# A change to a kernel

A Trainium2 kernel in raw Bass for eight cores. Each change is traced through the code before it is run; then its result is given, and at the end why.

## The inputs

From the reference program:

~~~python
kernel_name = 'mk_decoder_postln_d1_seqx_r4_13d3c4'
~~~

The reference program's inputs, by name, type and shape, before any split over the cores:

~~~text
x: float32 [4, 1024, 256]
ctx_1024: float32 [4, 154, 256]
L0_attn_A_log: float32 [64]
L0_attn_B: float32 [64, 256]
L0_attn_C: float32 [256, 64]
L0_attn_D: float32 [256]
L0_attn_delta: float32 [256]
L0_attn_gamma: float32 [256]
L0_attn_beta: float32 [256]
L0_attn_freq_align: float32 [256]
L0_attn_reward: float32 [256]
L0_xattn_Wq: float32 [256, 256]
L0_xattn_Wkv: float32 [256, 512]
L0_xattn_Wout: float32 [256, 256]
L0_xattn_bout: float32 [256]
L0_ffn_w1_w: float32 [1024, 256]
L0_ffn_w1_s: float32 [1024]
L0_ffn_w2_w: float32 [1024, 256]
L0_ffn_w2_s: float32 [1024]
L0_ffn_h1_w: float32 [1024, 1024]
L0_ffn_h1_s: float32 [1024]
L0_ffn_h2_w: float32 [1024, 1024]
L0_ffn_h2_s: float32 [1024]
L0_ffn_w3_w: float32 [256, 1024]
L0_ffn_w3_s: float32 [256]
~~~

## The kernel

This version passes the check below. Parts that the changes do not touch are left out, as marked.

~~~python
import numpy as np
from collections import namedtuple
from contextlib import ExitStack
import concourse.bass as bass
from concourse import mybir
ALU = mybir.AluOpType
ACT = mybir.ActivationFunctionType
AX_X = mybir.AxisListType.X
F32 = mybir.dt.float32
F32R = mybir.dt.float32r
BF16 = mybir.dt.bfloat16
I32 = mybir.dt.int32
# ... lines 13 to 15 left out
B, L, D = 4, 1024, 256
# ... lines 17 to 20 left out
NS = 64
HD = D // 2
M = 154
H, DH = 16, 16
# ... lines 25 to 27 left out
KP = 1184
KT = 10
CK = KP - L
KE = CK + L // 2
TAIL_PAD = CK - P
TAIL = KEYS - P * (KT - 1)
# ... lines 34 to 58 left out
TR = 16 * len(TERMS)
# ... lines 60 to 67 left out
class Area:
# ... lines 69 to 77 left out
    def split(self, name, shape):
        high = self.take(name + "_high", [P] + shape, F32R)
        first = self.next
        low = self.take(name + "_low", [P] + shape, F32R)
        return high, low, Area(self.nc, first).take(name + "_raw", [P] + shape)
def dtype_size(dtype):
    return 2 if dtype == BF16 else 4
def split_low(eng, high, low, raw):
    return eng.tensor_tensor(low, raw, high.bitcast(F32), ALU.subtract)
def convolution(nc, m, a, sem):
    C, QT = 32, 4
    CD = D // QT
    BANKS = 4
# ... lines 91 to 192 left out
    def times_c(v, r):
        bank = P_BANK[r]
        sums = m.ps[:, bank:bank + 2, :].rearrange("p b (t s d) -> p s d (b t)", t=NT // 2, s=2)
        for s in range(2):
            c = cta[:, CD * s:CD * s + CD].unsqueeze(2).to_broadcast([P, CD, NT])
            last = v.tensor_tensor(CP[:, r, s], sums[:, s], c, ALU.mult)
# ... lines 199 to 204 left out
    def sync(sp):
# ... lines 206 to 221 left out
        for rows, first in zip(m.K, (0, CK)):
            for o in range(MASKED, MR):
                sp.dma_start(rows[o:o + 1, :, :], m.one_rows[:, first:first + rows.shape[2]]).then_inc(m.one_ld, 16)
    def gpsimd(gp):
# ... lines 226 to 241 left out
        gp.memset(m.c[2][:, :, M:CK], 0.0).then_inc(pool, 1)
# ... lines 243 to 259 left out
        gp.memset(m.one_rows[:, M:CK], 0.0).then_inc(m.ones, 1)
# ... lines 261 to 268 left out
            to = m.select[:, 0, part, :, DH * t:DH * (t + run)].rearrange("p h (r d) -> p h r d", r=run)
            gp.tensor_copy(to, heads.unsqueeze(2).to_broadcast([P, HG, run, DH])).then_inc(m.sel_rd, 1)
        for t, run in TERM_RUNS:
            for part in range(run):
                gp.tensor_copy(m.select[:, 1, part, :, DH * (t + part):DH * (t + part + 1)], heads).then_inc(m.sel_rd, 1)
        gp.wait_ge(w_ld, 64)
        raw = m.c[2]
        gp.tensor_copy(raw[:, :, CK:].rearrange("p k (r n) -> p k r n", r=HG - 1),
                       raw[:, :, P:CK].unsqueeze(2).to_broadcast([P, 2, HG - 1, TAIL_PAD])).then_inc(pool, 1)
        for n, (high, low, raw) in enumerate((m.w, m.c)):
            gp.wait_ge(w_hi, n + 1)
            split_low(gp, high[:, :, :], low[:, :, :], raw[:, :, :]).then_inc(m.wsp, 2)
        gp.wait_ge(m.y_ad, 4)
        for rows, name, cols, first, to, n in ((m.K[0], "key_mask_rows", KP, L, 0, CK), (m.K[0], "key_mask_rows", KP, 0, CK, KE - CK),
                                               (m.K[1], "key_mask_rows", KP, KE - CK, 0, KP - KE), (m.Q, "tile_rows", OWN, 0, 0, OWN)):
            src = bass.AP(a[name].tensor, first, [[cols, NO], [0, H], [1, n]])
            gp.dma_start(rows[TR:MASKED, :, to:to + n], src).then_inc(m.fixed_ld, 16)
    def scalar(act):
        for g in range(QT):
            act.dma_start(dg[C * g:C * g + C, :, :],
                          a["conv_rows"][:, CD * g:CD * g + CD].partition_broadcast(C)).then_inc(dg_ld, 16)
        act.wait_ge(par, 16)
        act.activation(e_col[:, :], column(A_COL), ACT.Exp).then_inc(a_dn, 1)
        act.activation(e_row[:, :], column(A_ROW, NS), ACT.Exp).then_inc(a_dn, 1)
        act.wait_ge(io, 4)
        act.wait_ge(v_dn, 2)
        act.activation(window[:, 0:C], down_row[:, :], ACT.Exp, scale=z_col[:, 0:1]).then_inc(a_dn, 1)
        for r in range(QT):
            rows = slice(C * r, C * r + C)
            act.activation(prev[rows, :], z_row[rows, :], ACT.Exp, scale=to_end[rows, r:r + 1]).then_inc(a_dn, 1)
        act.activation(whole[:, :], up_row[:, C - 1:P - 1:C], ACT.Exp, scale=z_col[:, 0:1]).then_inc(a_dn, 1)
        act.activation(decay[:, :], column(OWN_LAG, 3), ACT.Exp, scale=z_col[:, 0:1]).then_inc(a_dn, 1)
        act.activation(carried[:, :], up_row[:, 0:C], ACT.Exp, scale=z_col[:, 0:1]).then_inc(a_dn, 1)
        for r in range(QT):
            act.wait_ge(xc_mm, r + 1)
            act.activation(XC[:, :, NT * r:NT * r + NT], m.ps[:, XC_BANK + r, :].rearrange("p (t d) -> p d t", t=NT),
                           ACT.Copy).then_inc(xc_cp, 1)
        act.wait_ge(sp_dn, 3)
        tile_sums, states = CP[:, QT - 1], SR[:, 0]
        for o, col in ((0, SECOND), (1, FIRST)):
            act.activation(states[:, :, :, o::2], tile_sums[:, :, :, 1 - o::2], ACT.Copy,
                           scale=column(col)).then_inc(sx, 1)
        act.wait_ge(s1_mm, 1)
        to, of = by_chunk(slice(0, 2))
        act.activation(to, of, ACT.Copy).then_inc(s1_cp, 1)
        act.wait_ge(w_ld, 64)
        for n, (high, low, raw) in enumerate((m.w, m.c)):
            if n:
                act.wait_ge(pool, 18)
            act.activation(high[:, :, :], raw[:, :, :], ACT.Copy).then_inc(w_hi, 1)
        for b in (1, 3):
            to, of = conv_out(b)
            act.wait_ge(y_mm, b + 1)
            act.activation(to, of, ACT.Copy).then_inc(y_ac, 1)
        act.wait_ge(pool, 3)
        act.activation(table[:, :], m.eps[:, 0:1], ACT.Sqrt)
        act.wait_ge(m.wo_ld, 32)
        act.activation(m.wo[0][:, :, :], m.wo[2][:, :, :], ACT.Copy).then_inc(w_hi, 1)
        def deviation(r, g):
            sl = slice(GT * g, GT * g + GT)
            act.wait_ge(ln_v[r], GT * g + GT)
            act.activation(sd[:, r, sl], mv[:, r, sl, 1], ACT.Sqrt, bias=m.eps[:, 0:1]).then_inc(ln_s[r], 1)
        def normalise(g):
            act.wait_ge(sh_rd, g + 1)
            for t in range(GT * g, GT * g + GT):
                act.activation(m.x1[:, t, :], Y[:, t, :], ACT.Identity,
                               scale=rs[:, 1, t:t + 1], bias=shift[:, t:t + 1]).then_inc(x1_rd, 1)
        def high(i):
            kt, tg = i % 2, i // 2
            act.wait_ge(tr, i + 1)
            act.activation(m.x1h[:, kt, 512 * tg:512 * tg + 512], m.ps[:, i, :], ACT.Copy).then_inc(tr_h, 1)
# ... lines 340 to 352 stand in the diff
        v.wait_ge(a_dn, 2)
        v.tensor_scalar(z_col[:, :], e_col[:, :], column(DELTA), -1.0, ALU.mult, ALU.mult).then_inc(v_dn, 1)
        v.tensor_scalar(z_row[:, :], e_row[:, :], column(DELTA), -1.0, ALU.mult, ALU.mult).then_inc(v_dn, 1)
        v.tensor_tensor(cta[:, :], column(C_COLS, HD), column(FA_COLS, HD), ALU.mult).then_inc(v_dn, 1)
        v.wait_ge(pool, 4)
        v.tensor_reduce(same[:, :], m.ident[:, :].rearrange("p (g l) -> p l g", g=QT), AX_X, ALU.add).then_inc(v_dn, 1)
        v.wait_ge(dg_ld, 16 * QT)
        v.tensor_tensor(dfa[:, :], dg[:, D_ROW, :], dg[:, FA_ROW, :], ALU.mult).then_inc(v_dn, 1)
        for o, col in ((0, FIRST), (1, SECOND)):
            v.tensor_scalar(reward2[:, :, o], dg[:, REWARD, :], column(col), None, ALU.mult).then_inc(rw, 1)
        v.wait_ge(v_dn, 5)
        v.tensor_tensor(DD[:, :, :], same[:, :].unsqueeze(1).to_broadcast([P, CD, C]),
                        dfa[:, :].unsqueeze(2).to_broadcast([P, CD, C]), ALU.mult).then_inc(v_dn, 1)
        v.wait_ge(v_dn, 6)
        per = C // BANKS
        for n, bank in enumerate(TZ_BANKS):
            v.wait_ge(tz_mm, min(n, 2) + 1)
            ls = slice(per * bank, per * bank + per)
            v.tensor_tensor(TZ[:, :, ls], m.ps[:, bank, :].rearrange("p (l d) -> p d l", l=per), DD[:, :, ls],
                            ALU.add).then_inc(tz_cp, 1)
        own, other, pair = (decay[:, i:i + 1] for i in range(3))
        def step(out, state, by, add):
            return v.scalar_tensor_tensor(out.rearrange("p s d t -> p (s d t)"), state.rearrange("p s d t -> p (s d t)"),
                                          by, add.rearrange("p s d t -> p (s d t)"), ALU.mult, ALU.add)
        for r in range(2):
            v.wait_ge(part_mm, r + 1)
            times_c(v, r).then_inc(part_rd, 1)
        v.wait_ge(a_dn, 10)
        v.wait_ge(part_rd, 2)
        step(CP[:, 1], CP[:, 0], whole[:, 0:1], CP[:, 1]).then_inc(sp_dn, 1)
        for r in range(2, QT):
            v.wait_ge(part_mm, r + 1)
            times_c(v, r).then_inc(part_rd, 1)
            v.wait_ge(part_rd, r + 1)
            v.wait_ge(sp_dn, r - 1)
            step(CP[:, r], CP[:, r - 1], whole[:, 0:1], CP[:, r]).then_inc(sp_dn, 1)
        v.wait_ge(sp_dn, 3)
        pairs = "p s d j -> p (s d) j"
        ce, r0, rj, cs = (x.rearrange(pairs) for x in (CP[:, QT - 1], R0[:, :, :, :], R[:, :, :, :], SR[:, 0]))
        v.tensor_scalar(r0, ce[:, :, 0::2], other, None, ALU.mult).then_inc(sv, 1)
        v.wait_ge(sv, 1)
        v.scalar_tensor_tensor(rj, ce[:, :, 1::2], own, r0, ALU.mult, ALU.add).then_inc(sv, 1)
        for j in range(1, 3):
            v.wait_ge(sv, 1 + j)
            v.scalar_tensor_tensor(rj[:, :, j], rj[:, :, j - 1], pair, rj[:, :, j], ALU.mult, ALU.add).then_inc(sv, 1)
        v.wait_ge(sv, 4)
        v.wait_ge(sx, 2)
        for o, by in ((0, own), (1, other)):
            v.scalar_tensor_tensor(cs[:, :, 2 + o::2], rj[:, :, 0:3], by, cs[:, :, 2 + o::2], ALU.mult,
                                   ALU.add).then_inc(cs_rd, 1)
        v.wait_ge(cs_rd, 2)
        for r in range(1, QT):
            step(SR[:, r], SR[:, 0], whole[:, r - 1:r], CP[:, r - 1]).then_inc(cs_rd, 1)
        v.wait_ge(s1_mm, 1)
        to, of = by_chunk(slice(2, BANKS))
        v.tensor_copy(to, of).then_inc(s1_cp, 1)
        v.wait_ge(ln_ld, 16)
        v.wait_ge(x_ld, 16)
        v.tensor_tensor(XB[:, :, :], X[:, :, :], ln_rows[:, 1, :].unsqueeze(1).to_broadcast([P, NT, D]),
                        ALU.add).then_inc(xb_rd, 1)
        for b in (0, 2):
            to, of = conv_out(b)
            v.wait_ge(y_mm, b + 1)
            v.tensor_copy(to, of).then_inc(y_ad, 2)
        v.wait_ge(y_ad, BANKS)
        v.wait_ge(y_ac, 2)
        def statistics(r, g):
            for t in range(GT * g, GT * g + GT):
                v.bn_stats(stats[:, r, t, :], Y[:, t, :]).then_inc(st_rd[r], 1)
            for t in range(GT * g, GT * g + GT):
# ... lines 423 to 457 left out
    def tensor(pe):
# ... lines 459 to 466 left out
        for i in range(C):
            for g in range(QT):
                h = g // 2
                l = (i + C // BANKS * h) % C
                half, first = slice(NS * h, NS * h + NS), CD * (l % (C // BANKS))
                mm = nc.tensor.matmul(m.ps[C * g:C * g + C, l // (C // BANKS), first:first + CD],
                                      window[half, C - 1 - l:2 * C - 1 - l], cta[half, CD * (g % 2):CD * (g % 2) + CD],
# ... lines 474 to 481 left out
                                      X[rows, :, CD * g:CD * g + CD], start=True, stop=True, tile_position=(C * r, C * g))
            mm.then_inc(xc_mm, 1)
        def part_sums(first):
            for h, tg in ((0, 0), (1, 1), (0, 1), (1, 0)):
                for r in range(first, first + 2):
                    rows = slice(C * r, C * r + C)
                    mm = nc.tensor.matmul(m.ps[NS * h:NS * h + NS, P_BANK[r] + tg, :], prev[rows, :],
                                          X[rows, 4 * tg:4 * tg + 4, HD * h:HD * h + HD], start=True, stop=True,
                                          tile_position=(C * r, NS * h))
                    if (h, tg) == (1, 0):
                        mm.then_inc(part_mm, 1)
        pe.wait_ge(a_dn, 7)
        pe.wait_ge(tz_cp, BANKS)
        part_sums(0)
        pe.wait_ge(xc_cp, QT)
        part_sums(2)
        pe.wait_ge(part_rd, 2)
        for i in range(CD):
            for g in range(QT):
                d, rows = (i + DB * g) % CD, slice(C * g, C * g + C)
                mm = nc.tensor.matmul(m.ps[rows, d // DB, C * (d % DB):C * (d % DB) + C], TZ[rows, d, :], XC[rows, d, :],
                                      start=True, stop=True, tile_position=(C * g, C * g))
        mm.then_inc(s1_mm, 1)
        pe.wait_ge(cs_rd, 2)
        pe.wait_ge(part_rd, 4)
        pe.wait_ge(a_dn, 10)
        for r in range(QT):
            pe.wait_ge(cs_rd, 2 + r)
            for g in (0, 2, 1, 3):
                half = slice(NS * (g // 2), NS * (g // 2) + NS)
                mm = nc.tensor.matmul(m.ps[C * r:C * r + C, Y_BANK + g, :], carried[half, :],
                                      SR[half, r, g % 2].rearrange("p d t -> p (d t)"),
                                      start=True, stop=False, skip_group_check=True, tile_position=(NS * (g // 2), C * r))
        mm.then_inc(carry, 1)
        pe.wait_ge(carry, 1)
        pe.wait_ge(s1_cp, 2)
        pe.wait_ge(rw, 2)
        for g in range(QT):
            row = C * g
            nc.tensor.matmul(m.ps[0:C, Y_BANK + g, :].rearrange("p (d t) -> p d t", t=NT)[:, :, 0:2],
                             m.ident[row:row + 1, row:row + C], reward2[row:row + 1, :, :],
                             start=False, stop=False, skip_group_check=True, tile_position=(row, 0))
        for r in range(QT):
            for g in range(QT):
                rows = slice(C * g, C * g + C)
                mm = nc.tensor.matmul(m.ps[C * r:C * r + C, Y_BANK + g, :], m.ident[rows, rows],
                                      S1[rows, :, NT * r:NT * r + NT], start=False, stop=True,
                                      skip_group_check=True, tile_position=(C * g, C * r))
                if r == QT - 1:
                    mm.then_inc(y_mm, 1)
    def keep_busy(pe, count):
        for _ in range(count):
            nc.tensor.matmul(m.ps[:, 3, :], m.ident_bf[:, :], m.mask[:, 0:512], start=True, stop=True)
    def transposes(pe, tg):
        pe.wait_ge(pool, 9)
        pe.wait_ge(x1_rd, 4 * tg + 4)
        for i in range(2 * tg, 2 * tg + 2):
            kt = i % 2
            for j in range(4):
                mm = nc.tensor.transpose(m.ps[:, i, P * j:P * j + P],
                                         m.x1[:, 4 * tg + j, P * kt:P * kt + P], m.ident[:, :])
            mm.then_inc(tr, 1)
    m.pool, m.w_hi = pool, w_hi
    m.y_ac = y_ac
    return dict(sync=sync, gpsimd=gpsimd, scalar=scalar, vector=vector, tensor=tensor, transposes=transposes, keep_busy=keep_busy)
def projections(nc, m, a, sem):
    big = Area(nc, m.arena)
    parts = big.take("parts", [P, 8, 3, 512], BF16)
    Unit = namedtuple("Unit", "kind mt first cols slot bank")
    c0, k0, qa0 = Unit("c", 0, 0, CK, 0, 4), Unit("k", 0, 0, 512, 1, 4), Unit("q", 0, 0, 256, 2, 5)
    c1, k1, qa1 = Unit("c", 1, 0, CK, 3, 5), Unit("k", 1, 0, 512, 4, 0), Unit("q", 1, 0, 256, 5, 1)
# ... lines 553 to 560 stand in the diff
    s1 = sem("part1_taken_off")
    p2 = sem("part2_ready")
    s2 = sem("part2_taken_off")
    p3 = sem("part3_ready")
    wr = [sem(f"parts_written_{n}") for n in range(6)]
    def done(unit, order):
        return order.index(unit) + 1
    def part(unit, i):
        return parts[:, unit.slot, i, unit.first % 512:unit.first % 512 + unit.cols]
    def bank(unit):
        return m.ps[:, unit.bank, 0:unit.cols]
    def scale(unit):
        return DH ** -0.5 if unit.kind == "q" else 1.0
    turns = [("v", NT), ("v", NT + 1), ("v", 0), ("v", 1), ("c", 0), ("k", 0), ("qa", 0), ("c", 1), ("k", 1), ("qa", 1)]
    turns += [(kind, h) for h in (2, 3) for kind in ("c", "k", "qa")]
    turns += [(kind, h) for h in range(2) for kind in ("qb", "kl")]
    turns += [(kind, h) for h in range(2, HG) for kind in ("qb", "kl")] + [("v", t) for t in range(2, NT)]
    turn_mm = sem("turn_done")
    turn_cp = sem("turn_copied")
    m.turn_cp, m.turns = turn_cp, len(turns)
    m.p3, m.parts_by_pe = p3, len(BY_PE)
    m.writes = list(zip(wr, (32, 16, 16, 32, 16, 16)))
    m.pool_steps = 14 + HG
    def turn_bank(n):
        return 6 + n % 2
    def sync(sp):
        def write(dram, k0, unit, cols, n):
            sp.dma_start(dram[unit.mt].rearrange("t p l -> p t l")[:, :, k0:k0 + cols],
                         parts[:, unit.slot, :, 0:cols]).then_inc(wr[n], 16)
        def load_keys(g, half, n, count):
            sp.wait_ge(wr[n], 16 * count)
            rows, dram = m.K[half], m.k_dram[half]
            cols = rows.shape[2]
            for part, (t, run) in enumerate(TERM_RUNS):
                source = (g // 2 * 3 + part) * P * cols + HG * (g % 2) * cols
                src = bass.AP(dram.tensor, source, [[0, run], [H // 2 * cols, DH], [1, HG * cols]])
                sp.dma_start(rows[DH * t:DH * (t + run), HG * g:HG * g + HG, :], src).then_inc(m.qk_ld[g - 1], 16)
        def load_queries(g, n):
            sp.wait_ge(wr[n], 16)
            for t, run in TERM_RUNS:
                to = m.Q[DH * t:DH * (t + run), HG * g:HG * g + HG, :]
                src = bass.AP(m.q_dram.tensor, g // 2 * 3 * P * OWN + HG * (g % 2) * OWN,
                              [[H // 2 * OWN, DH * run], [OWN, HG], [1, OWN]])
                sp.dma_start(to, src).then_inc(m.qk_ld[g - 1], 16)
        sp.wait_ge(p3, done(c0, BY_PE))
        write(m.k_dram[0], 0, c0, CK, 0)
# ... lines 607 to 629 stand in the diff
        gp.wait_ge(m.w_hi, 3)
        split_low(gp, m.wo[0][:, :, :], m.wo[1][:, :, :], m.wo[2][:, :, :]).then_inc(m.wosp, 2)
    def first_part(act, unit):
        act.wait_ge(qk_mm, done(unit, PROJECTED))
        act.activation(part(unit, 0), bank(unit), ACT.Copy, scale=scale(unit)).then_inc(p1, 1)
    def second_part(act, unit):
        act.wait_ge(s1, done(unit, BY_PE))
        act.activation(part(unit, 1), bank(unit), ACT.Copy, scale=scale(unit)).then_inc(p2, 1)
    def third_part(act, unit):
        act.wait_ge(s2, done(unit, BY_PE))
        act.activation(part(unit, 2), bank(unit), ACT.Copy, scale=scale(unit)).then_inc(p3, 1)
    def turn_copy(act, n):
        kind, i = turns[n]
        b = turn_bank(n)
        act.wait_ge(turn_mm, n + 1)
        if kind == "v" and i <= NT:
            copy = act.activation(m.V[:, i, :, 0:DH], m.ps[:, b, 0:D].rearrange("p (h d) -> p h d", h=H), ACT.Copy)
        elif kind == "v":
            act.wait_ge(m.pool, m.pool_steps)
            for h in range(HG):
                copy = act.activation(m.VT[32 * h:32 * h + TAIL, :, 32 * h:32 * h + DH],
                                      m.ps[32 * h:32 * h + TAIL, b, 0:D].rearrange("p (g h d) -> p h g d", g=NG, h=HG)[:, h],
                                      ACT.Copy)
        else:
            rows, first, cols = {"c": (m.K[0], 0, CK), "k": (m.K[0], CK, 512), "kl": (m.K[1], 0, 512),
                                 "qa": (m.Q, 0, 256), "qb": (m.Q, 256, 256)}[kind]
            copy = act.activation(rows[0:TR, i, first:first + cols], m.ps[0:TR, b, 0:cols], ACT.Copy)
        copy.then_inc(turn_cp, 1)
    def context_parts(act, i):
        (first_part, second_part, third_part)[i](act, c0)
        (first_part, second_part, third_part)[i](act, c1)
# ... lines 661 to 666 stand in the diff
        turn_copy(act, 6)
        turn_copy(act, 7)
        first_part(act, qb0)
        first_part(act, kl0)
        turn_copy(act, 8)
        turn_copy(act, 9)
        second_part(act, qb0)
        second_part(act, kl0)
        for n in range(10, 13):
            turn_copy(act, n)
        third_part(act, qb0)
        third_part(act, kl0)
        for n in range(13, 20):
            turn_copy(act, n)
        first_part(act, k1)
# ... lines 682 to 693 stand in the diff
            turn_copy(act, n)
        second_part(act, qb1)
        second_part(act, kl1)
        for n in range(26, 28):
            turn_copy(act, n)
        third_part(act, qb1)
        third_part(act, kl1)
    def moving(unit, kt):
        if unit.kind == "q":
            j = unit.first // P
            return [x[:, kt, :].rearrange("p (j o l) -> p j o l", o=2, l=P)[:, j:j + 2, 0, :] for x in (m.x1h, m.x1l)]
        return [x[:, kt, unit.first:unit.first + unit.cols] for x in ((ch, cl) if unit.kind == "c" else (m.x1h, m.x1l))]
    def project(pe, unit):
        w0 = (0 if unit.kind == "q" else D) + P * unit.mt
        for kt in range(2):
            xh, xl = moving(unit, kt)
            for i, (wt, xt) in enumerate(((wh, xl), (wl, xh), (wh, xh))):
                mm = nc.tensor.matmul(bank(unit), wt[:, kt, w0:w0 + P], xt, start=(kt == 0 and i == 0),
                                      stop=(kt == 1 and i == 2))
        mm.then_inc(qk_mm, 1)
    def take_off(pe, unit, i):
        pe.wait_ge((p1, p2)[i], done(unit, CAST))
        nc.tensor.matmul(bank(unit), m.minus[:, int(unit.kind == "q"), :], part(unit, i), start=False, stop=True,
                         skip_group_check=True).then_inc((s1, s2)[i], 1)
    def value_tile(b, t):
        high, low = (w[:, :, 2 * D:3 * D] for w in (wh, wl))
        x, c = ((m.x1h, m.x1l), slice(P * t, P * t + P)) if t < NT else ((ch, cl), slice(0, P) if t == NT else slice(P, None))
        for i, (kt, wt, xt) in enumerate((kt, wt, xt) for kt in range(2)
                                         for wt, xt in ((high, x[1]), (low, x[0]), (high, x[0]))):
            mm = nc.tensor.matmul(m.ps[:, b, 0:D], xt[:, kt, c], wt[:, kt, :], start=(i == 0), stop=(i == 5))
        return mm
    def select(pe, b, kind, h):
        unit = {"c": c0, "k": k0, "qa": qa0, "qb": qb0, "kl": kl0}[kind]
        pe.wait_ge(p3, done(unit, BY_PE))
        for i in range(3):
            mm = nc.tensor.matmul(m.ps[0:TR, b, 0:unit.cols], m.select[:, int(unit.kind == "q"), i, h, :], part(unit, i),
                                  start=(i == 0), stop=(i == 2))
        return mm
    def turn(pe, first, last):
        for n in range(first, last):
            kind, i = turns[n]
            if n >= 2:
                pe.wait_ge(turn_cp, n - 1)
            (value_tile(turn_bank(n), i) if kind == "v" else select(pe, turn_bank(n), kind, i)).then_inc(turn_mm, 1)
    m.turn, m.take_off, m.k1, m.qa1, m.qb1, m.kl1, m.qb0, m.kl0 = turn, take_off, k1, qa1, qb1, kl1, qb0, kl0
    def context(pe):
        pe.wait_ge(m.wsp, 4)
        pe.wait_ge(m.y_ad, 4)
        pe.wait_ge(m.y_ac, 2)
        project(pe, c0)
        project(pe, c1)
        turn(pe, 0, 2)
        pe.wait_ge(m.ones, NO + 5)
        for i in range(2):
            take_off(pe, c0, i)
            take_off(pe, c1, i)
    def first_half(pe):
        pe.wait_ge(m.tr_l, 2)
        pe.wait_ge(p3, done(c1, BY_PE))
        project(pe, k0)
        project(pe, qa0)
        turn(pe, 2, 4)
        for unit in (k0, qa0):
            take_off(pe, unit, 0)
        project(pe, k1)
        project(pe, qa1)
# ... lines 760 to 767 stand in the diff
        turn(pe, 8, 10)
    def last_units(pe):
        pe.wait_ge(p3, done(qa1, BY_PE))
        project(pe, qb1)
        project(pe, kl1)
    m.last_units = last_units
    return dict(sync=sync, gpsimd=gpsimd, scalar=scalar, context=context, first_half=first_half, second_half=second_half)
def score_plan():
    own = [(kt, P, P * (kt // 2)) for kt in range(NT)]
    return own[0:6] + [(NT, P, 0), (NT + 1, TAIL, 0)] + own[6:]
def key_column(kt):
    return CK + P * kt if kt < NT else P * (kt - NT)
def keys(m, rows, head, first, n):
    tile = m.K[first // KE]
    first -= KE * (first // KE)
    return tile[0:rows, head, first:first + n]
def max_plan():
    units = []
    for h in range(HG):
        units += [(h, [(0, 0, CK, 256), (256, 0, 0, M)], slice(0, 1), 0, 1, 256 + M, 256),
                  (h, [(0, 1, CK, 512)], slice(1, 2), 0, 1, 512, 0),
                  (h, [(0, 2, CK, 512)], slice(2, 3), 0, 1, 512, None),
                  (h, [(0, 2, CK + 512, 256), (256, 2, 0, M)], slice(2, 3), 1, 1, 256 + M, 256),
                  (h, [(0, 3, CK, 512)], slice(3, 4), 0, 1, 512, None),
                  (h, [(0, 3, CK + 512, 512)], slice(3, 4), 1, 1, 512, 0),
                  (h, [(0, 1, 0, M), (M, 3, 0, M)], slice(1, 4, 2), 2, 2, M, None)]
    return units
def attention(nc, m, a, sem):
    RPS = 3
    AHEAD = 2
    Q, V, VT, mxp = m.Q, m.V, m.VT, m.mxp
    area = Area(nc, m.attention_work)
    OT = area.take("out_transposed", [P, 512])
    rc = area.take("denominator_inverse", [P, NO, HG])
    negm = area.take("minus_max", [P, HG * NO])
    rst = area.take("minus_max_rest", [P, HG * NO])
    M3 = area.take("minus_max_parts", [P, 3, HG * NO], BF16)
    MT = area.take("minus_max_rows", [3 * HG * NO, P], BF16)
    m.low_bits = area.take("low_halves", [P, len(WEIGHT_PIECES)])
    m.scales = area.take("ffn_scales", [P, len(SCALED), 8])
    m.late_work = area.next
    PR = area.take("probabilities", [P, RPS, 2, 2, 512])
    masked = [m.x1[:, t, :].bitcast(BF16) for t in (1, 3)]
    assert area.next <= m.end
    m.weights = {}
    weights = Area(nc, m.arena)
    for name, kts, cols in WEIGHTS:
        first = weights.next
        rounded = weights.take(name + "_rounded", [P, kts, cols], F32R)
        m.weights[name] = (rounded, Area(nc, first).take(name + "_raw", [P, kts, cols]))
    done_heads = Area(nc, m.K_address)
    m.oh = done_heads.take("attention_t_high", [P, 2, OWN], F32R)
    m.ol = done_heads.take("attention_t_low", [P, 2, OWN], F32R)
    m.ol_end = done_heads.next
    mr = [sem(f"max_rows_loaded_{n}") for n in range(NG)]
    rows_mm = sem("first_max_rows_turned")
    nat = sem("max_scores_done")
    red = sem("max_bank_read")
    mx = sem("max_chain")
    mt_tr = sem("max_rows_transposed")
    mt_rd = sem("max_rows_ready")
    s_mm = sem("score_pair_done")
    e_dn = sem("exp_pair_done")
    k_dn = sem("pair_masked")
    p_dn = sem("pv_step_done")
    o_cp = sem("pv_bank_read")
    ot_tr = sem("out_transposed_back")
    r_dn = sem("inverse_ready")
    o_rd = sem("out_ready")
    turn = sem("waits_carried")
# ... lines 838 to 913 left out
    def scalar(act):
# ... lines 915 to 917 left out
        for n in range(28, 30):
            m.turn_copy(act, n)
# ... lines 920 to 1070 left out
    def tensor(pe):
        def unit(n, u):
# ... lines 1073 to 1076 left out
            for col, i, k0, kn in pieces:
                mm = nc.tensor.matmul(m.ps[:, bank, col:col + kn], Q[0:MASKED, HG * n + h, P * i:P * i + P],
                                      keys(m, MASKED, HG * n + h, k0, kn), start=True, stop=True)
            mm.then_inc(nat, 1)
        def first_max_rows():
            pe.wait_ge(mx, 5)
            for h in range(HG):
                for i in range(NO):
                    mm = nc.tensor.matmul(m.ps[TR:MR, 2 + h, P * i:P * i + P], m.first_rows[:, NO * h + i, 0:MR - TR],
                                          m.ident_bf[:, :], start=True, stop=True, tile_position=(0, TR))
                if h % 2:
                    mm.then_inc(rows_mm, 1)
        def max_rows(n):
            pe.wait_ge(mx, n * 5 + 5)
            pe.wait_ge(m.turn_cp, m.turns)
            if n >= 2:
                pe.wait_ge(o_rd, n - 1)
            nc.tensor.transpose(m.ps[0:3 * HG * NO, 7, 0:P // 2].bitcast(BF16),
                                M3[:, :, :].rearrange("p a b -> p (a b)"), m.ident_bf[:, :]).then_inc(mt_tr, 1)
        def scores(n, si, pr):
            kt, rows, off = steps[si]
            if n == 0 and si == 0:
                pe.wait_ge(mr[0], pr + 1)
            if n and si == 0 and pr == 0:
                pe.wait_ge(mr[n], 16)
            u = 2 * (n * NSP + si) + pr
            b0 = 2 + 2 * (u % 2)
            if rows < P and pr == 1:
                return
            if u >= 2:
                pe.wait_ge(e_dn, u - 1)
            if rows < P:
                pe.sem_inc(turn, 1)
                for h in range(HG):
                    mm = nc.tensor.matmul(m.ps[32 * h:32 * h + 32, b0, :], keys(m, MR, HG * n + h, key_column(kt), 32),
                                          Q[:, HG * n + h, :], start=True, stop=True, tile_position=(0, 32 * h))
                mm.then_inc(s_mm, 2)
                return
            for j in range(2):
                mm = nc.tensor.matmul(m.ps[:, b0 + j, off:512], keys(m, MR, HG * n + 2 * pr + j, key_column(kt), P),
                                      Q[:, HG * n + 2 * pr + j, off:512], start=True, stop=True)
            mm.then_inc(s_mm, 1)
        def pv(n, si):
            kt, rows, off = steps[si]
            gs = n * NSP + si
            pe.wait_ge(e_dn, 2 * gs + 2)
            if kt < NT and kt % 2 == 0:
                pe.wait_ge(k_dn, n * NT + kt + 2)
            if kt == 0:
                pe.wait_ge(*((o_cp, n) if n else (m.p3, m.parts_by_pe)))
            if rows < P:
                nc.tensor.matmul(m.ps[:, 6, :], VT[:, n, :], PR[:, gs % RPS, 0, 0, :],
                                 start=False, stop=(si == NSP - 1)).then_inc(p_dn, 1)
                return
            for h in range(HG):
                mm = nc.tensor.matmul(m.ps[32 * h:32 * h + 32, 6, off:512], V[:, kt, HG * n + h, :],
                                      PR[:, gs % RPS, h // 2, h % 2, off:512],
                                      start=(kt == 0), stop=(si == NSP - 1), tile_position=(0, 32 * h))
            mm.then_inc(p_dn, 1)
        pe.wait_ge(m.pool, 18)
        pe.wait_ge(m.fixed_ld, 64)
        pe.wait_ge(m.one_ld, 96)
        for h in range(HG):
            pe.wait_ge(m.turn_cp, 7 + 3 * h)
            unit(0, 2 * h)
            unit(0, 2 * h + 1)
            if h < 2:
                for each in (m.qb0, m.kl0):
                    m.take_off(pe, each, h)
                m.turn(pe, 10 + 3 * h, 13 + 3 * h)
            else:
                m.turn(pe, 16 + 2 * (h - 2), 18 + 2 * (h - 2))
        for h in range(HG):
            pe.wait_ge(m.turn_cp, 18 + 2 * h)
            for u in range(2 * HG + 5 * h, 2 * HG + 5 * h + 5):
# ... lines 1152 to 1159 stand in the diff
            for each in (m.qb1, m.kl1):
                m.take_off(pe, each, i)
            m.turn(pe, 24 + 2 * i, 26 + 2 * i)
        first_max_rows()
        pe.wait_ge(m.p3, m.parts_by_pe)
        pe.wait_ge(m.qk_ld[0], LOADS)
        first_scores = [(si, pr) for si in range(AHEAD) for pr in range(2)]
        for u in range(FRONT):
            unit(1, u)
            if u in (1, 2):
                m.turn(pe, 27 + u, 28 + u)
            if u >= FRONT - len(first_scores):
                scores(0, *first_scores[u - FRONT + len(first_scores)])
        pe.wait_ge(red, NU + FRONT)
        for n in range(NG):
            for slot in range(SLOTS):
                si, part = slot // 3, slot % 3
                if part == 1:
                    pv(n, si)
                elif si + AHEAD < NSP:
                    scores(n, si + AHEAD, part // 2)
                elif n + 1 < NG:
                    scores(n + 1, si + AHEAD - NSP, part // 2)
                for ahead, u in units_at(n, slot):
                    if u == 0:
                        pe.wait_ge(m.qk_ld[ahead - 1], LOADS)
                    unit(ahead, u)
                if slot == normalise_slot - 1 and n:
                    out_rows(pe, n - 1, slice(0, NO), 7, n - 1)
                if slot == rows_slot(n) and n + 1 < NG:
                    max_rows(n + 1)
                if (n, slot) == (HALF_OUT[0], 3 * HALF_OUT[1] - 1):
                    pe.wait_ge(o_rd, 2)
                    pe.wait_ge(red, NG * NU)
                    transposed_out(pe, 0, 0, range(NO))
    return dict(sync=sync, gpsimd=gpsimd, scalar=scalar, vector=vector, tensor=tensor)
def output_and_ffn(nc, m, a, out, sem):
    w1, w2, h1, h2, w3 = (m.weights[name] for name, *_ in WEIGHTS)
    rows, work = Area(nc, m.ol_end), Area(nc, m.late_work)
    gate = rows.split("gated", [8, OWN])
    gel1 = rows.split("gelu1", [8, OWN])
    gel2 = gate
    assert rows.next <= m.attention_work
    z = work.take("x2", [P, NO, D])
    xh = work.take("x2_t_high", [P, 2, OWN], F32R)
    xl = work.take("x2_t_low", [P, 2, OWN], F32R)
    y = work.take("out_rows", [P, NO, D])
    stats = work.take("ln_stats_d", [P, 2, NO, 6])
    mv = work.take("ln_mean_var_d", [P, 2, NO, 2])
    sd = work.take("ln_sd_d", [P, 2, NO])
    rs = work.take("ln_rs_d", [P, 2, NO])
    shift = work.take("ln_minus_mean_rs_d", [P, NO])
    table = work.take("table_loads", [P, 4])
    ones = work.take("ones", [P, 1])
    low_max = work.take("low_halves_layer_max", [P, len(LAYERS)])
    low_any = work.take("low_any", [P, len(LAYERS)])
    needed = work.take("low_needed", [1, len(LAYERS)], I32)
    assert work.next <= m.end
    s1, s2, s3, s4 = (m.scales[:, i, :] for i in range(len(SCALED)))
    s5 = m.bout
    wh, wl, _ = m.wo
    oh, ol = m.oh, m.ol
    pj = sem("projected")
    z_r = sem("x2_sum_ready")
    bs = sem("ln_stats_ready_d")
    ba = sem("ln_variance_ready_d")
    sq = sem("ln_sd_ready_d")
    rr = sem("ln_rs_and_shift_ready_d")
    x2r = sem("x2_02_ready")
    x2rv = sem("x2_13_ready")
# ... lines 1230 to 1290 left out
    def gpsimd(gp):
        for ready, done, (high, low, raw) in ((hh_r, hl_r, gate), (yh_r, yl_r, gel1), (gh_r, gl_r, gel2)):
            for mt in range(7):
                gp.wait_ge(ready, mt + 1)
                split_low(gp, high[:, mt, :], low[:, mt, :], raw[:, mt, :]).then_inc(done, 1)
# ... lines 1296 to 1298 left out
    def scalar(act):
        def load_table(i, function):
            act.activation(table[:, i:i + 1], m.eps[:, 0:1], function)
        def deviation(r, half, j):
            act.wait_ge(ba, NO * r + 2 * j + 2)
            act.activation(sd[:, r, half], mv[:, r, half, 1], ACT.Sqrt, bias=m.eps[:, 0:1]).then_inc(sq, 1)
# ... lines 1305 to 1309 left out
        for j, half in enumerate(HALVES):
            deviation(0, half, j)
# ... lines 1312 to 1320 left out
        def high(mt):
            act.wait_ge(h_r, mt + 1)
            act.activation(gate[0][:, mt, :], gate[2][:, mt, :], ACT.Copy).then_inc(hh_r, 1)
        for mt in range(8):
# ... lines 1325 to 1327 left out
            if mt:
                high(mt - 1)
        high(7)
# ... lines 1331 to 1340 left out
        for j, half in enumerate(HALVES):
            deviation(1, half, j)
        act.wait_ge(rr, 4 + 2)
        act.activation(y[:, 0, :], y[:, 0, :], ACT.Identity, scale=rs[:, 1, 0:1], bias=shift[:, 0:1]).then_inc(o_r0, 1)
    def vector(v):
# ... lines 1346 to 1354 left out
        def tile_statistics(r, src, half):
            for t in range(half.start, half.stop):
                v.bn_stats(stats[:, r, t, :], src[:, t, :]).then_inc(bs, 1)
        def variances(r, half):
            for t in range(half.start, half.stop):
                v.wait_ge(bs, NO * r + t + 1)
                v.bn_aggr(mv[:, r, t, :], stats[:, r, t, :]).then_inc(ba, 1)
        def inverse(r, half, j):
            v.wait_ge(sq, 2 * r + j + 1)
            v.reciprocal(rs[:, r, half], sd[:, r, half]).then_inc(rr, 1)
            v.wait_ge(rr, 4 * r + 2 * j + 1)
        def shifts(r, half):
            v.scalar_tensor_tensor(shift[:, half], mv[:, r, half, 0], -1.0, rs[:, r, half], ALU.mult,
                                   ALU.mult).then_inc(rr, 1)
        def last_low(high, low, raw, ready, done):
            v.wait_ge(ready, 8)
            v.wait_ge(done, 7)
            split_low(v, high[:, 7, :], low[:, 7, :], raw[:, 7, :]).then_inc(done, 1)
        v.wait_ge(m.p_dn, m.p_steps)
        v.memset(ones[:, :], 1.0).then_inc(one_r, 1)
        for j, half in enumerate(HALVES):
            m.normalise(v, NG - 1, half, ROWS_BANK[j], NG - 1 + j)
# ... lines 1377 to 1382 left out
        for j, half in enumerate(HALVES):
            v.wait_ge(pj, j + 1)
            bank = PROJECT_BANK + 2 * j
            v.tensor_tensor(z[:, half, :], m.ps[:, bank:bank + 2, 0:D], x1[:, half, :], ALU.add).then_inc(z_r, 1)
            v.wait_ge(z_r, j + 1)
            if j == 0:
                tile_statistics(0, z, half)
                variances(0, half)
# ... lines 1391 to 1396 left out
        def normal(t, r, rows, done):
            v.tensor_scalar(rows[:, t, :], rows[:, t, :], mv[:, r, t, 0:1], rs[:, r, t:t + 1], ALU.subtract,
                            ALU.mult).then_inc(done, 1)
# ... lines 1400 to 1451 left out
    def tensor(pe):
# ... lines 1453 to 1460 left out
        def products(w, xs, exact):
            high, low = xs
            return [(w[0], low), (w[0], high)] if exact else [(w[1], low.bitcast(F32)), (w[1], high.bitcast(F32))]
# ... lines 1464 to 1481 left out
        for j, half in enumerate(HALVES):
            m.out_rows(pe, NG - 1, half, ROWS_BANK[j], NG - 1 + j)
        for q in range(2, NO):
            project(q, 0, range(3))
        for j, half in enumerate(HALVES):
            pe.wait_ge(m.o_rd, NG + j)
            m.transposed_out(pe, 1, O_BANK[j], range(half.start, half.stop))
# ... lines 1489 to 1522 left out
        def hidden(w, xs, banks, ready, free, exact, done, after):
# ... lines 1524 to 1531 left out
            for mt in range(8):
# ... lines 1533 to 1538 left out
                mm.then_inc(done, 1)
# ... lines 1540 to 1566 left out
def build(nc, a, out):
    m = Mem()
    with ExitStack() as st:
        def sem(name):
            return st.enter_context(nc.semaphore(name))
        m.ps = st.enter_context(nc.psum_tensor("psum", [P, 8, 512], F32))
# ... lines 1573 to 1597 left out
        m.k_dram = [nc.dram_tensor(f"k_scratch_{n}", [2, 3, P, cols], BF16).ap() for n, cols in enumerate((KE, KP - KE))]
# ... lines 1599 to 1620 left out
        def _(pe):
            conv["tensor"](pe)
            proj["context"](pe)
# ... lines 1624 to 1655 left out
def kernel(**inputs):
# ... lines 1657 to 1664 left out
    for h in range(2):
        half = slice(NS * h, NS * h + NS)
        params[half, C_COLS:C_COLS + HD] = c_t[:, HD * h:HD * h + HD]
        params[half, FA_COLS:FA_COLS + HD] = fa[HD * h:HD * h + HD]
# ... lines 1669 to 1703 left out
    for core in range(NCORES):
        y[core // 2, :, core % 2] = r.results[core]["out"].reshape(NO, P, D)
    return y.reshape(B, L, D)
~~~

## The check

Each version is built for the chip and then run in the instruction-level simulator with its race detector on. The run must end, and the outputs must be finite and agree with the reference within bounds. A version can fail by a data race, a semaphore race, a deadlock, NaN or inf, wrong values, a read of memory that it has not written, or a refusal by the build. The simulator fills memory that was never written with NaN and refuses most reads of bytes that still belong to an earlier tile.

## Change 1, to the kernel above

~~~diff
--- before.py
+++ after.py
@@ -340,13 +340,13 @@
         def load_exp_table(act):
             act.activation(table[:, :], m.eps[:, 0:1], ACT.Exp)
         m.load_exp_table = load_exp_table
-        context, half, copy = m.context_parts, m.first_half_parts, m.turn_copy
+        context, half, more, copy = m.context_parts, m.first_half_parts, m.second_channels_parts, m.turn_copy
         for step, *args in ((deviation, 0, 0), (deviation, 0, 1), (context, act, 0), (deviation, 1, 0), (context, act, 1),
                             (deviation, 1, 1), (normalise, 0), (normalise, 1), (context, act, 2), (copy, act, 0),
                             (deviation, 0, 2), (deviation, 0, 3), (high, 0), (high, 1), (copy, act, 1), (deviation, 1, 2),
                             (half, act, 0), (deviation, 1, 3), (normalise, 2), (normalise, 3), (half, act, 1),
-                            (copy, act, 2), (high, 2), (high, 3), (copy, act, 3), (half, act, 2), (copy, act, 4),
-                            (copy, act, 5)):
+                            (copy, act, 2), (high, 2), (high, 3), (more, act, 0), (half, act, 2), (copy, act, 3),
+                            (more, act, 1), (copy, act, 4), (copy, act, 5), (more, act, 2)):
             step(*args)
     def vector(v):
         v.wait_ge(par, 16)
@@ -553,8 +553,8 @@
     qb0, kl0 = Unit("q", 0, 256, 256, 2, 2), Unit("k", 0, 512, 512, 6, 3)
     qb1, kl1 = Unit("q", 1, 256, 256, 5, 1), Unit("k", 1, 512, 512, 7, 0)
     PROJECTED = (c0, c1, k0, qa0, k1, qa1, qb0, kl0, qb1, kl1)
-    CAST = (c0, c1, k0, qa0, qb0, kl0, k1, qa1, qb1, kl1)
-    BY_PE = (c0, c1, k0, qa0, qb0, kl0, k1, qa1, qb1, kl1)
+    CAST = (c0, c1, k0, qa0, k1, qa1, qb0, kl0, qb1, kl1)
+    BY_PE = (c0, c1, k0, qa0, k1, qa1, qb0, kl0, qb1, kl1)
     (wh, wl, _), (ch, cl, _) = m.w, m.c
     qk_mm = sem("qk_matmul_done")
     p1 = sem("part1_ready")
@@ -607,23 +607,23 @@
         sp.wait_ge(p3, done(k0, BY_PE))
         write(m.k_dram[0], CK, k0, 512, 0)
         load_keys(1, 0, 0, 2)
+        write(m.k_dram[0], 0, c1, CK, 3)
+        sp.wait_ge(p3, done(k1, BY_PE))
+        write(m.k_dram[0], CK, k1, 512, 3)
         sp.wait_ge(p3, done(qb0, BY_PE))
         write(m.q_dram, 0, qb0, 512, 1)
         sp.wait_ge(p3, done(kl0, BY_PE))
         write(m.k_dram[1], 0, kl0, 512, 2)
-        write(m.k_dram[0], 0, c1, CK, 3)
+        load_keys(2, 0, 3, 2)
         load_queries(1, 1)
         load_keys(1, 1, 2, 1)
-        sp.wait_ge(p3, done(k1, BY_PE))
-        write(m.k_dram[0], CK, k1, 512, 3)
-        load_keys(2, 0, 3, 2)
+        load_keys(3, 0, 3, 2)
         sp.wait_ge(p3, done(qb1, BY_PE))
         write(m.q_dram, 0, qb1, 512, 4)
         sp.wait_ge(p3, done(kl1, BY_PE))
         write(m.k_dram[1], 0, kl1, 512, 5)
         load_queries(2, 4)
         load_keys(2, 1, 5, 1)
-        load_keys(3, 0, 3, 2)
         load_queries(3, 4)
         load_keys(3, 1, 5, 1)
     def gpsimd(gp):
@@ -661,6 +661,10 @@
     def first_half_parts(act, i):
         (first_part, second_part, third_part)[i](act, k0)
         (first_part, second_part, third_part)[i](act, qa0)
+    def second_channels_parts(act, i):
+        (first_part, second_part, third_part)[i](act, k1)
+        (first_part, second_part, third_part)[i](act, qa1)
+    m.second_channels_parts = second_channels_parts
     m.context_parts, m.first_half_parts, m.turn_copy = context_parts, first_half_parts, turn_copy
     def scalar(act):
         m.load_exp_table(act)
@@ -682,12 +686,8 @@
         first_part(act, qa1)
         for n in range(20, 22):
             turn_copy(act, n)
-        second_part(act, k1)
-        second_part(act, qa1)
         for n in range(22, 24):
             turn_copy(act, n)
-        third_part(act, k1)
-        third_part(act, qa1)
         first_part(act, qb1)
         first_part(act, kl1)
         for n in range(24, 26):
@@ -760,8 +760,13 @@
     def second_half(pe):
         for unit in (k0, qa0):
             take_off(pe, unit, 1)
+        for unit in (k1, qa1):
+            take_off(pe, unit, 0)
         pe.wait_ge(m.sel_rd, len(TERM_RUNS) + len(TERMS))
-        turn(pe, 4, 8)
+        turn(pe, 4, 6)
+        for unit in (k1, qa1):
+            take_off(pe, unit, 1)
+        turn(pe, 6, 8)
         pe.wait_ge(m.tr_l, 4)
         project(pe, qb0)
         project(pe, kl0)
@@ -1152,8 +1157,6 @@
                 unit(0, u)
             if h < 2:
                 m.turn(pe, 20 + 2 * h, 22 + 2 * h)
-                for each in (m.k1, m.qa1):
-                    m.take_off(pe, each, h)
             if h == 2:
                 m.last_units(pe)
         for i in range(2):
~~~

### Trace

1. Hunks in order.
   - Convolution `scalar` tail: adds `more = m.second_channels_parts`. Inserts `more` 0, 1 and 2 around `half` 2 and copies 3, 4 and 5.
   - `CAST` and `BY_PE` put k1 and qa1 at places 5 and 6, and qb0 and kl0 at 7 and 8. Semaphores p1, p2, p3, s1 and s2 are counted by these.
   - `sync`: the c1 and k1 writes (wr[3]) move ahead of qb0 and kl0. `load_keys(2, 0, 3, 2)` and `load_keys(3, 0, 3, 2)` move up.
   - New `second_channels_parts`, covering parts slots 4 and 5 and banks 0 and 1.
   - Projections `scalar`: second and third parts of k1 and qa1 are removed.
   - `second_half`: take-offs of k1 and qa1 are added around turns 4 to 7.
   - Attention `tensor`: the k1 and qa1 take-offs in the `h < 2` branch are removed.

2. Does the earlier cast deadlock? In `first_half` PE projects c0, c1, k0, qa0, k1, qa1, so qk_mm reaches 6, and `more` 0 waits for 5 and 6. p1 then holds 5 and 6. In `second_half`, `take_off(k0, 1)` and `take_off(qa0, 1)` need p2 at 3 and 4, given by `half` 1. `take_off(k1, 0)` needs p1 >= 5 and raises s1 to 5. Turn 4 needs turn_cp >= 3, turn 5 needs turn_cp >= 4 (copy 3) and p3 >= 3 (`half` 2). `more` 1 waits for s1 at 5 and 6, which PE posts before turn 4. `take_off(k1, 1)` needs p2 >= 5, from `more` 1. Turn 6 needs turn_cp >= 5 (copy 4), queued on ACT before `more` 2. No cycle here.

3. Are s1, s2 and p3 in `BY_PE` order? PE takes off c0, c1, k0, qa0, k1, qa1, then qb0 and kl0 in the first attention loop, then qb1 and kl1. Third parts follow the same order on ACT. The new lists fit p2, p3, s1 and s2.

4. Does `sync` read finished parts? The c1 write follows `sp.wait_ge(p3, done(k0, BY_PE))`, value 3, which is past c1's 2. The k1 write waits for p3 >= 5. wr[3] then gets 32, and both `load_keys` on it wait for `16 * count` = 32. The loads go to heads 8 to 15 of K[0], while group 0's turn copies write only heads 0 to 3. `load_keys(2, 1, 5, 1)` still follows the kl1 write. This hunk closes.

5. Which first parts remain in projections `scalar`? After `for n in range(13, 20): turn_copy(act, n)` the printed kernel has `first_part(act, k1)`. The hunk that follows opens with the context line `first_part(act, qa1)`. Only the `second_part` and `third_part` lines carry a minus. Both first parts therefore stay, although `more` 0 has already run them.

6. p1 on ACT by hand:
   - c0, c1, k0, qa0: 1 to 4.
   - `more` 0, k1 and qa1: 5 and 6.
   - qb0 and kl0: 7 and 8, matching `CAST`.
   - The leftover k1 and qa1: 9 and 10.
   - qb1 and kl1: 11 and 12.

   But `done(qb1, CAST)` is 9 and `done(kl1, CAST)` is 10.

7. What does the leftover `first_part(act, k1)` touch? Its wait is `act.wait_ge(qk_mm, done(unit, PROJECTED))`, value 5, long met. It reads bank 0 and writes `parts[:, 4, 0, 0:512]`. Bank 0 now holds the projection less two parts, so the high part is replaced by a small remainder.

8. Who else uses slot 4? `sync` issues `write(m.k_dram[0], CK, k1, 512, 3)` once p3 >= 5, and that DMA reads `parts[:, 4, :, 0:512]`. Its completion goes to wr[3]. Before its second write of the slot, ACT waits on turn_mm, qk_mm, s1 and s2 only. The printed PE waits behind those turns are pool, fixed_ld, one_ld, turn_cp, p1, p2 and p3, none of them wr[3]. one_ld belongs to DMAs issued earlier on `sync`; the DMA page of the Trainium skill says completion is not FIFO per issuing engine, and that only a DMA's full semaphore count shows its data movement is done. So the DMA read and the ACT write are not ordered by any printed line. The head of `unit` is left out, as are the vector waits.

9. Is there a second unordered pair? After the `h` loop PE runs `take_off(pe, qb1, 0)`, which waits for p1 >= 9. The leftover k1 cast meets it. ACT writes `part(qb1, 0)`, slot 5 columns 256 to 511, only after copy 23. The h = 3 wait `pe.wait_ge(m.turn_cp, 24)` also proves only copy 23. PE's take-off may thus read slot 5 and write bank 1 while ACT reads bank 1 and writes slot 5. The Trainium skill's PSUM page treats a PE write and an ACT read of the same bank and quadrant at the same time as a collision. `take_off(kl1, 0)` at p1 >= 10 has the same hole on bank 0. Before the change, p1 at 9 meant the qb1 cast itself.

10. Could `last_units` overwrite bank 1 under the leftover casts? At h = 2 PE waits for turn_cp >= 22. That is copy 21, behind both leftovers on ACT, whose queue the Trainium skill calls strict FIFO. That pair is ordered.

11. Values, had the races been absent: the leftover qa1 cast replaces `parts[:, 5, 0, 0:256]` before `write(m.q_dram, 0, qb1, 512, 4)`, which waits for p3 >= 9. Groups 2 and 3 would load first-half queries without their high part, finite but far off. This is certain, but shows only at the final comparison.

12. Semaphore race? Every p1 increment comes from ACT, in one order, so the shifted count is a wrong threshold and not competing increments. Nothing starves either, since the counts are only too high.

13. Weighing: the leftover `first_part` of k1 and qa1 breaks the kernel. The slot 4 DMA read against the ACT rewrite, then the qb1 and kl1 take-offs against their casts, would be met during the run, before any output is compared. Wrong queries rank behind them. The forecast is a data race reported by the detector.

Verdict before the run: it fails with a data race (chance of passing: 3 in 100).

### Result

The version failed with a data race.

~~~text
RaceCondition: Single-core race (core 0)
WRITE(parts_110) without proper synchronization with prior op READ(parts_110) that updates parts_written_3 to 32, but this WRITE only waited on parts_written_3 >= 0. The prior op is SDMA packets on HWDGE queue of SP (qSPDynamicHW) engines 0,1,2,3,4,5,6,7,8,9,10,11,12,13,14,15 (#21 on engine 0).
Prior Instruction I-188 :  SP DMACopy wait:S[part3_ready]>=5 out=[dt.bfloat16@k_scratch_0_set+258208:[[672, 128], [86016, 3], [1, 512]]] in=[dt.bfloat16@parts_110_set+6144:[[12288, 128], [512, 3], [1, 512]]] queue=qSPDynamicHW mode=Copy oob_is_err=True cce_op=AluOpType.bypass single_packet=False ant_dge_precooked=True  update:S[parts_written_3]+=16
Current Instruction I-656 : ACT Activation wait:S[qk_matmul_done]>=5 out=[dt.bfloat16@parts_110_set+6144:[[12288, 128], [1, 512]]] in=[dt.float32@psum_set:[[4096, 128], [1, 512]], 0, 1, 0] func=ActivationFunctionType.Copy  update:S[part1_ready]++1
~~~

## Trying a fix

Steps 5 to 8 found this: I-656, waiting for qk_matmul_done >= 5, is the leftover k1 cast, rewriting parts at +6144 while I-188's read, counted by parts_written_3 up to 32, is unordered. The change omitted deleting both leftover casts; a repair must remove them.

~~~diff
--- before.py
+++ after.py
@@ -683,6 +683,4 @@
         for n in range(13, 20):
             turn_copy(act, n)
-        first_part(act, k1)
-        first_part(act, qa1)
         for n in range(20, 22):
             turn_copy(act, n)
~~~

Slots 4 and 5 then get each k1 and qa1 part once, before their DMA reads. p1 ends at 10, with qb1 at 9 and kl1 at 10 as CAST says, which also closes step 9. last_units waits for p3 >= 6, after qa1's last bank read. Every printed wait for turn_cp, s1 and s2 can still be met. The remaining risk is a left-out line that relied on the old order, or the earlier key loads, hidden by the first race. Chance of passing: 86 in 100.

The patched version passed the check.

The pass confirms that nothing else in the change fails the check once both leftover casts are gone; the patched version was not run on a chip. The patch cures the fault, adds no wait and gives up no part of the change. The two deletions were tested only together, so the run does not separate k1 from qa1. No other printed place needs mending, and the risk seen in left-out lines did not show.

## Why change 1 failed

The deciding rule comes from the message and from the DMA page of the Trainium skill: only the full completion count shows that the transfer is finished. In the earlier kernel the same two lines were the only first casts, and the k1 write waited for the third part, which followed them.

A chip would be harmed. The slot 4 DMA may well have ended by then, but the leftover qa1 cast always replaces `part(qa1, 0)` before the q_dram write. The surplus p1 counts also release the qb1 and kl1 take-offs early (not run).

The trace in hindsight. The forecast of the failure was right, by the right cause: step 5 found the surviving lines, and step 8 found the pair that was reported. Recounting p1, the turn_cp waits and the p3 waits bears out the steps' numbers. Two details are false, and neither changes the verdict. Step 2 says that `first_half` projects c0 and c1, but `context` projects them before it; qk_mm still reaches 6 after `first_half`. Step 8's list of printed PE waits omits `pe.wait_ge(m.sel_rd, ...)` and `pe.wait_ge(m.tr_l, 4)` in `second_half`; neither is wr[3]. Steps 7 and 11 assume what banks 0 and 1 hold at the leftover casts; the banks used by the attention `unit` are left out, so that content is unproved. The result settles step 8's doubt about unseen waits. Step 9's early take-offs were not reported; the patched version lacks them, since qb1 and kl1 give p1 9 and 10.

To carry over. When a change moves a multi-stage cast earlier on a queue, check that every stage's old call is removed. A surviving call rewrites a buffer that a DMA may be reading, and shifts every later count on its semaphore.
